# Scharr edge tokens, causal latent attention and sign-weight feed-forward for sixteen images

A Trainium2 kernel in raw Bass, and a series of changes to it. Each change is traced through the code, then its result is given.

The kernel handles 16 images in three software-pipelined phases, `front`, `attention` and `tail`, which every engine walks with `steps` (Pool has no `tail`). In `front`, `act` and `dve` form a gray image, `sp` stores it to `gray_dram` and reloads it as shifted bands in `rows`, and `pe` applies the Scharr filters, normalisation transposes and latent projections, while queries and keys are cut into bf16 parts in DRAM. `attention` reads those parts into `q_st` and `k_st`, finds row maxima, and adds them to the key-major scores through rows `KQ:KM`, where `k_st` holds ones. `tail` projects, normalises and applies the sign weights. Double-buffered slots are picked by `At`, and semaphores, mostly counted per image, order the engines and DMAs.

## The inputs

The reference program's inputs, by name, type and shape:

~~~text
x: float32 [16, 3, 256, 256]
L0_tok_scharr: float32 [2, 1, 3, 3]
L0_attn_W_dq: float32 [256, 64]
L0_attn_W_uq: float32 [64, 256]
L0_attn_W_dkv: float32 [256, 64]
L0_attn_W_uk: float32 [64, 256]
L0_attn_W_uv: float32 [64, 256]
L0_attn_W_o: float32 [256, 256]
L0_ffn_weight: float32 [256, 256]
~~~

## The kernel

This version passes the check below. Parts that the changes do not touch are left out, as marked.

~~~python
import concourse.bass as bass
from concourse import mybir
from contextlib import ExitStack
F32 = mybir.dt.float32
BF16 = mybir.dt.bfloat16
ALU = mybir.AluOpType
ACT = mybir.ActivationFunctionType
AX = mybir.AxisListType
P = 128
IMAGES = 16
CH = 3
S = 256
D = 256
T = S // P
DC = 64
H = 16
DK = D // H
GRAY = (0.2989, 0.587, 0.114)
EPS = 1e-5
TAPS = 3
FILTERS = 2
RB = 32
NB = S // RB
RI = RB + TAPS - 1
KC = TAPS * RI
W2 = D + 2
PARTS = 3
SLOTS = 2 * PARTS
SLOTS_OF_PART = (slice(0, 5, 4), slice(1, 6, 4), slice(2, 4))
PRODUCTS = 6
FROM_Q = ((0, 0), (1, 0), (0, 2))
FROM_K = ((4, 1), (4, 1), (3, 1))
KQ = PRODUCTS * DK
KM = KQ + PARTS
G = 4
NG = H // G
HALF = H // T
VW = 32
MASK = -3.0e38
SCALE = DK ** -0.5
def held(count):
    return max(count, 0) if isinstance(count, int) else count
class At:
    def __init__(self, j, u, off):
        self.n = 2 * j + (u + off)
        self.slot = (u + off) % 2
        self.turn = j + ((u + off) // 2 + 1)
        self.live = not isinstance(self.n, int) or 0 <= self.n < IMAGES
def steps(engine, step, ahead, behind, first=None, last=None):
    first = -ahead if first is None else first
    last = IMAGES - 1 + behind if last is None else last
    lo = (behind + 3) // 2 * 2
    hi = (IMAGES - ahead) // 2 * 2
    for k in range(first, lo):
        step(k // 2, k % 2)
    if last >= hi:
        with engine.Fori(lo // 2, hi // 2) as j:
            for u in range(2):
                step(j, u)
    for k in range(hi, last + 1):
        step(k // 2, k % 2)
def build(nc, x, scharr, w_dq, w_uq, w_dkv, w_uk, w_uv, w_o, w_ffn, out):
    gray_dram = nc.dram_tensor("gray_padded", [IMAGES, S + 2, W2], F32, kind="Internal").ap()
    parts_dram = nc.dram_tensor("qk_parts", [IMAGES, SLOTS, T, P, S], BF16, kind="Internal").ap()
    attn_dram = nc.dram_tensor("attn_scratch", [IMAGES, S, D], F32, kind="Internal").ap()
    with ExitStack() as ctx:
        def sb(name, shape, dt=F32):
            return ctx.enter_context(nc.sbuf_tensor(name, shape, dt))
        def sem(name):
            return ctx.enter_context(nc.semaphore(name))
# ... lines 71 to 84 left out
        bank = ctx.enter_context(nc.psum_tensor("bank", [P, 8, 512], F32))
        shared = sb("shared", [P, 8192])
        x_sb = shared[:, 0:2 * CH * T * D].rearrange("p (s c t w) -> p s c t w", s=2, c=CH, t=T)
        rows = shared[:, 4096:8192].rearrange("p (s b w) -> p s b w", s=2, b=NB)
        gray = sb("gray", [P, 2, T, W2])
        edge = sb("edge", [P, T, FILTERS, D])
        stats = sb("stats", [P, T, 6])
# ... lines 92 to 105 left out
        q_st = sb("q_st", [P, 2, H, S], BF16)
        k_st = sb("k_st", [P, 2, H, S], BF16)
        v_now = sb("v_now", [P, 2, T, H, VW])
        neg_max = sb("neg_max", [P, T, H])
# ... lines 110 to 134 left out
        ps_z = [bank[:, b, :].rearrange("p (t d) -> p t d", t=T) for b in (6, 7)]
        taps = neg_max[:, :, :].rearrange("p t h -> p (t h)")[:, 0:FILTERS * TAPS] \
            .rearrange("p (f y) -> p f y", f=FILTERS)
        diag = v_now[:, 0, 0, :, :].rearrange("p h d -> p (h d)")[:, 0:TAPS * RB] \
            .rearrange("p (y m) -> p y m", y=TAPS)
        zeros = v_now[:, 0, 1, :, :].rearrange("p h d -> p (h d)")[0:IMAGES, 0:W2]
        raw_q = v_now[:, 1, 0, :, :].rearrange("p h d -> p (h d)")[:, 0:D]
        raw_k = v_now[:, 1, 0, :, :].rearrange("p h d -> p (h d)")[:, D:2 * D]
# ... lines 143 to 150 left out
        zeroed = sem("zeroed")
        edges_out = sem("edges_out")
        cleared = sem("cleared")
        drawn = sem("drawn")
        padded = sem("padded")
        band_step = sem("band_step")
        band_ready = sem("band_ready")
        compared = sem("compared")
        signed = sem("signed")
        turned = sem("turned")
        up_ready = sem("up_ready")
        sign_ready = sem("sign_ready")
        ones_set = sem("ones_set")
        passed = [sem(f"passed{i}") for i in range(3)]
        x_in = [sem(f"x_in{i}") for i in range(2)]
        gray_out = [sem(f"gray_out{i}") for i in range(2)]
        rows_in = [sem(f"rows_in{i}") for i in range(2)]
        parts_out = [sem(f"parts_out{i}") for i in range(2)]
        bordered = sem("bordered")
        red_done = sem("red_done")
        green_done = sem("green_done")
        gray_done = sem("gray_done")
        filters_done = sem("filters_done")
        abs_done = sem("abs_done")
        h_done = sem("h_done")
# ... lines 176 to 210 left out
        recip_done = sem("recip_done")
        attn_done = sem("attn_done")
        attn_out = sem("attn_out")
        a_in = [sem(f"a_in{s}") for s in range(2)]
# ... lines 215 to 229 left out
        block = ctx.enter_context(nc.Block())
        @block.sync
        def _(sp):
            def load_x(a):
                sp.dma_start(x_sb[:, a.slot, :, :, :],
                             x[bass.ds(a.n, 1)].rearrange("a c (t p) w -> p (a c) t w", p=P)
                             ).then_inc(x_in[a.slot], 16)
            def front(j, u):
                later, ahead, done = At(j, u, 4), At(j, u, 2), At(j, u, -3)
                if done.live:
                    sp.wait_ge(part2_done, done.n + 1)
                    sp.sem_inc(passed[0])
                    sp.dma_start(parts_dram[bass.ds(done.n, 1)].rearrange("a c t p s -> p (a c t) s"),
                                 parts[:, done.slot, :, :, :].rearrange("p c t s -> p (c t) s")
                                 ).then_inc(parts_out[done.slot], 16)
                if ahead.live:
                    image = ahead.n * ((S + 2) * W2)
                    starts = [image + dx if isinstance(image, int) else sp.snap(image + dx)
                              for dx in range(TAPS)]
                    sp.wait_ge(gray_done, ahead.n + 1)
                    sp.sem_inc(passed[0])
                    sp.dma_start(gray_dram[bass.ds(ahead.n, 1), 1:S + 1, :]
                                 .rearrange("a (t p) w -> p (a t) w", p=P),
                                 gray[:, ahead.slot, :, :]).then_inc(gray_out[ahead.slot], 16)
                    if later.live:
                        load_x(later)
                    sp.wait_ge(filters_done, held(T * (ahead.n - 1)))
                    sp.sem_inc(passed[0])
                    sp.wait_ge(gray_out[ahead.slot], 16 * ahead.turn)
                    sp.sem_inc(passed[0])
                    if isinstance(ahead.n, int) and ahead.n < 2:
                        sp.wait_ge(edges_out, 32)
                        sp.wait_ge(padded, 3)
                    for dx in range(TAPS):
                        sp.dma_start(rows[dx * RI:(dx + 1) * RI, ahead.slot, :, :],
                                     bass.AP(gray_dram.tensor, starts[dx],
                                             [[W2, RI], [RB * W2, NB], [1, D]])
                                     ).then_inc(rows_in[ahead.slot], 16)
            block_of_slot = T * P * S
            def load_operands(a, hf):
                image = a.n * (SLOTS * block_of_slot)
                for st, pairs in ((q_st, FROM_Q), (k_st, FROM_K)):
                    for i, (first, stride) in enumerate(pairs):
                        start = image + (first * block_of_slot + hf * P * S)
                        start = start if isinstance(start, int) else sp.snap(start)
                        sp.dma_start(st[i * 2 * DK:(i + 1) * 2 * DK, a.slot, hf * HALF:(hf + 1) * HALF, :],
                                     bass.AP(parts_dram.tensor, start,
                                             [[stride * block_of_slot, 2], [HALF * S, DK], [1, HALF * S]])
                                     ).then_inc(st_in[a.slot][hf], 16)
            def rows_of_max(a, hf):
                sp.wait_ge(mt_copied, 2 * a.n + hf + 1)
                sp.sem_inc(passed[0])
                sp.dma_start(q_st[KQ:KM, a.slot, hf * HALF:(hf + 1) * HALF, :],
                             max_rows[:, :]).then_inc(row_in[hf], 16)
            def attention(j, u):
                ahead, here, done, past = At(j, u, 1), At(j, u, 0), At(j, u, -1), At(j, u, -2)
                if done.live:
                    rows_of_max(done, 1)
                if ahead.live and not (isinstance(ahead.n, int) and ahead.n < 1):
                    sp.wait_ge(k1_done, held(NG * (ahead.n - 2) + 2))
                    sp.sem_inc(passed[0])
                    load_operands(ahead, 0)
                if here.live:
                    rows_of_max(here, 0)
                if ahead.live and not (isinstance(ahead.n, int) and ahead.n < 1):
                    sp.wait_ge(k1_done, held(NG * (ahead.n - 1)))
                    sp.sem_inc(passed[0])
                    load_operands(ahead, 1)
                if past.live:
                    sp.wait_ge(attn_done, T * (past.n + 1))
                    sp.dma_start(attn_dram[bass.ds(past.n, 1)].rearrange("a (t p) d -> p (a t) d", p=P),
                                 attn[:, :, :]).then_inc(attn_out, 16)
            def tail(j, u):
                ahead, done = At(j, u, 2), At(j, u, -1)
                if ahead.live:
                    sp.wait_ge(at_done, held(ahead.n - 1))
                    if isinstance(ahead.n, int):
                        sp.wait_ge(attn_out, 16 * IMAGES if ahead.n >= 2 else 16 * (ahead.n + 3))
                    sp.dma_start(a_sb[:, ahead.slot, :, :],
                                 attn_dram[bass.ds(ahead.n, 1)].rearrange("a (t p) d -> p (a t) d", p=P)
                                 ).then_inc(a_in[ahead.slot], 16)
                if done.live:
                    sp.wait_ge(z_done, done.n + 1)
                    sp.dma_start(out[bass.ds(done.n, 1)].rearrange("a (t p) d -> p (a t) d", p=P),
                                 z[:, done.slot, :, :]).then_inc(z_out[done.slot], 16)
            LAST_X = IMAGES - 4
            load_x(At(0, 0, 0))
            load_x(At(0, 1, 0))
            sp.wait_ge(padded, 1)
            for dx in range(TAPS):
                sp.dma_start(taps[dx * RI:(dx + 1) * RI, :, :].unsqueeze(3),
                             bass.AP(scharr.tensor, scharr.offset + dx,
                                     [[0, RI], [TAPS * TAPS, FILTERS], [TAPS, TAPS], [1, 1]]),
                             allow_slow_non_contiguous=True).then_inc(taps_in, 16)
            sp.wait_ge(zeroed, 1)
            for row in (0, S + 1):
                sp.dma_start(gray_dram[:, row, :], zeros).then_inc(edges_out, 16)
            sp.dma_start(raw_q[0:DC, :], w_uq).then_inc(up_in, 16)
            sp.dma_start(raw_k[DC:2 * DC, :], w_uk).then_inc(up_in, 16)
            sp.dma_start(w_c[:, :, 0:DC], w_dq.rearrange("(t p) c -> p t c", p=P)).then_inc(weights_in, 16)
            sp.dma_start(w_c[:, :, DC:2 * DC], w_dkv.rearrange("(t p) c -> p t c", p=P)).then_inc(weights_in, 16)
            sp.dma_start(w_v[DC:2 * DC, :], w_uv).then_inc(weights_in, 16)
            sp.dma_start(raw_w, w_ffn.rearrange("(t p) i -> p t i", p=P)).then_inc(ffn_in, 16)
            sp.dma_start(w_out[:, :, :], w_o.rearrange("(t p) n -> p t n", p=P)).then_inc(weights_in, 16)
            steps(sp, front, 4, 3, first=-2, last=LAST_X)
            sp.wait_ge(parts_out[0], 16)
            load_operands(At(0, 0, 0), 0)
            load_operands(At(0, 0, 0), 1)
            for k in range(LAST_X + 1, IMAGES + 3):
                front(k // 2, k % 2)
            for s in range(2):
                sp.wait_ge(parts_out[s], 16 * IMAGES // 2)
            steps(sp, attention, 1, 2, first=0, last=IMAGES)
            for k in (-2, -1):
                tail(k // 2, k % 2)
            attention((IMAGES + 1) // 2, (IMAGES + 1) % 2)
            steps(sp, tail, 2, 1, first=0)
            sp.wait_ge(attn_out, 16 * IMAGES)
            for s in range(2):
                sp.wait_ge(z_out[s], 16 * IMAGES // 2)
        @block.gpsimd
        def _(pool):
            pool.memset(neg_max[:, :, :], 0.0).then_inc(padded, 1)
            for s in range(2):
                pool.wait_ge(padded, s + 1)
                pool.memset(rows[96:P, s, :, :], 0.0).then_inc(padded, 1)
            pool.wait_ge(padded, 3)
            pool.memset(v_now[:, 0, :, :, :], 0.0).then_inc(zeroed, 1)
            pool.memset(gray[:, :, :, 0:1], 0.0)
            pool.memset(gray[:, :, :, W2 - 1:W2], 0.0).then_inc(bordered, 1)
            pool.memset(ident[:, :], 0.0).then_inc(cleared, 1)
            pool.memset(ident_bf[:, :], 0.0).then_inc(cleared, 1)
            pool.memset(mask_qk[:, :, :], 0.0).then_inc(cleared, 1)
            pool.memset(mask_kq[:, :, :], 0.0).then_inc(cleared, 1)
            pool.memset(cap_kq[:, :], -MASK).then_inc(cleared, 1)
            pool.wait_ge(cleared, 5)
            pool.memset(k_st[KQ:KM, :, :, :], 1.0).then_inc(ones_set, 1)
            pool.wait_ge(ones_set, 1)
            pool.wait_ge(zeroed, 1)
            for dx in range(TAPS):
                if dx:
                    pool.wait_ge(drawn, dx)
                pool.affine_select(out=diag, in_=diag, compare_op=ALU.not_equal, fill=1.0,
                                   base=-dx * RI, pattern=[[-1, TAPS], [-1, RB]],
                                   channel_multiplier=1).then_inc(drawn, 1)
            pool.wait_ge(cleared, 5)
            for m in (ident, ident_bf):
                pool.affine_select(out=m[:, :], in_=m[:, :], compare_op=ALU.not_equal, fill=1.0, base=0,
                                   pattern=[[-1, P]], channel_multiplier=1).then_inc(drawn, 1)
            pool.affine_select(out=mask_qk[:, :, :], in_=mask_qk[:, :, :], compare_op=ALU.is_ge, fill=MASK,
                               base=0, pattern=[[0, G], [-1, P]], channel_multiplier=1).then_inc(drawn, 1)
            pool.affine_select(out=mask_kq[:, :, :], in_=mask_kq[:, :, :], compare_op=ALU.is_ge, fill=MASK,
                               base=0, pattern=[[0, 2], [1, P]], channel_multiplier=-1).then_inc(drawn, 1)
            pool.affine_select(out=cap_kq[:, :], in_=cap_kq[:, :], compare_op=ALU.is_ge, fill=MASK,
                               base=0, pattern=[[1, P]], channel_multiplier=-1).then_inc(drawn, 1)
            def front(j, u):
                done = At(j, u, -2)
                if done.live:
                    pool.wait_ge(part1_done, done.n + 1)
                    pool.tensor_tensor(parts[:, done.slot, SLOTS_OF_PART[2], :, :], rest[:, :, :, :],
                                       parts[:, done.slot, SLOTS_OF_PART[1], :, :],
                                       ALU.subtract).then_inc(part2_done, 1)
            def cut_max(a, hf):
                k = 2 * a.n + hf + 1
                heads = slice(hf * HALF, (hf + 1) * HALF)
                pool.wait_ge(max_hi_done, NG * a.n + 2 * hf + 2)
                pool.wait_ge(max_lo_done, NG * a.n + 2 * hf + 2)
                pool.wait_ge(mt_done, held(k - 1))
                pool.sem_inc(passed[1])
                pool.tensor_copy(max_parts[:, :, 0, :], neg_max[:, :, heads]).then_inc(cut[0], 1)
                pool.wait_ge(cut[0], k)
                pool.tensor_tensor(max_rest[:, :, :], neg_max[:, :, heads], max_parts[:, :, 0, :],
                                   ALU.subtract).then_inc(cut[1], 1)
                pool.wait_ge(cut[1], k)
                pool.sem_inc(passed[1])
                pool.tensor_copy(max_parts[:, :, 1, :], max_rest[:, :, :]).then_inc(cut[2], 1)
                pool.wait_ge(cut[2], k)
                pool.tensor_tensor(max_parts[:, :, 2, :], max_rest[:, :, :], max_parts[:, :, 1, :],
                                   ALU.subtract).then_inc(cut[3], 1)
            def attention(j, u):
                here, done = At(j, u, 0), At(j, u, -1)
                if done.live:
                    cut_max(done, 1)
                if here.live:
                    cut_max(here, 0)
                    pool.wait_ge(o_done, held(NG * (here.n - 1)))
                    pool.sem_inc(passed[1])
                    for t in range(T):
                        last = pool.tensor_copy(v_now[:, here.slot, t, :, 0:DK],
                                                v_all[:, bass.ds(here.n, 1), t, :]
                                                .rearrange("p a (h d) -> p (a h) d", d=DK))
                    last.then_inc(v_ready, 1)
            steps(pool, front, 0, 2)
            pool.wait_ge(band_ready, 1)
            pool.wait_ge(up_ready, 1)
            pool.wait_ge(edges_out, 32)
            pool.memset(v_now[:, :, :, :, DK:VW], 1.0).then_inc(ones_set, 1)
            pool.wait_ge(v_copied, IMAGES)
            pool.wait_ge(ones_set, 2)
            steps(pool, attention, 0, 1)
        @block.scalar
        def _(act):
            def front(j, u):
                ahead, here, done, past = At(j, u, 2), At(j, u, 0), At(j, u, -1), At(j, u, -2)
                if here.live:
                    for t in range(T):
                        act.wait_ge(filters_done, T * here.n + t + 1)
                        act.wait_ge(h_done, held(T * (here.n - 1) + t + 1))
                        nc.scalar.activation(edge[:, t, :, :], ps_edge[:, t, :, :], ACT.Abs).then_inc(abs_done, 1)
                if done.live:
                    act.wait_ge(xt_done, done.n + 1)
                    nc.scalar.copy(xn_t[:, :, :], ps_xt).then_inc(xt_copied, 1)
                if ahead.live:
                    act.wait_ge(x_in[ahead.slot], 16 * ahead.turn)
                    act.wait_ge(gray_out[ahead.slot], held(16 * (ahead.turn - 1)))
                    nc.scalar.activation(gray[:, ahead.slot, :, 1:D + 1], x_sb[:, ahead.slot, 0, :, :],
                                         ACT.Copy, scale=GRAY[0]).then_inc(red_done, 1)
                if here.live:
                    act.wait_ge(var_done, here.n + 1)
                    nc.scalar.activation(std[:, :], var[:, :], ACT.Sqrt).then_inc(std_done, 1)
                if past.live:
                    act.wait_ge(qk_done, past.n + 1)
                    act.wait_ge(parts_out[past.slot], held(16 * (past.turn - 1)))
                    nc.scalar.copy(parts[:, past.slot, SLOTS_OF_PART[0], :, :], ps_qk[:, :, :, :]
                                   ).then_inc(part0_done, 1)
                if done.live:
                    act.wait_ge(c_done, done.n + 1)
                    act.wait_ge(v_done, held(done.n - 1))
                    nc.scalar.copy(c_t[:, done.slot, :], ps_c).then_inc(c_copied, 1)
                if past.live:
                    act.wait_ge(v_done, past.n + 1)
                    nc.scalar.copy(v_all[:, bass.ds(past.n, 1), :, :].rearrange("p a t d -> p (a t) d"),
                                   ps_v).then_inc(v_copied, 1)
            def copy_max_rows(a, hf):
                act.wait_ge(mt_done, 2 * a.n + hf + 1)
                if hf:
                    act.wait_ge(row_in[0], 16 * (a.n + 1))
                else:
                    act.wait_ge(row_in[1], held(16 * a.n))
                nc.scalar.copy(max_rows[:, :], ps_mt[0:PARTS * HALF, 0:S]).then_inc(mt_copied, 1)
            def attention(j, u):
                here, done, past = At(j, u, 0), At(j, u, -1), At(j, u, -2)
                for g in range(NG):
                    at = NG * done.n + g
                    if done.live:
                        act.wait_ge(k0_done, at + 1)
                        act.wait_ge(o_done, held(at - NG + 1))
                        nc.scalar.activation(probs[:, g, :, 0:S], ps_k0, ACT.Exp,
                                             scale=SCALE).then_inc(exp0_done, 1)
                    if g == 0 and done.live:
                        copy_max_rows(done, 1)
                    if g == 2 and here.live:
                        copy_max_rows(here, 0)
                    if done.live:
                        act.wait_ge(capped, at + 1)
                        nc.scalar.activation(probs[:, g, :, S:S + P], ps_k1, ACT.Exp,
                                             scale=SCALE).then_inc(exp1_done, 1)
                    late = done if g >= 2 else past
                    if late.live:
                        lg = (g - 2) % NG
# ... lines 490 to 493 left out
            def tail(j, u):
                ahead, here, done = At(j, u, 1), At(j, u, 0), At(j, u, -1)
                if done.live:
                    act.wait_ge(yt_done, done.n + 1)
# ... lines 498 to 506 left out
            act.wait_ge(bordered, 1)
            steps(act, front, 2, 2)
            act.wait_ge(gray_done, IMAGES)
            act.wait_ge(filters_done, T * IMAGES)
            steps(act, attention, 0, 2)
            act.wait_ge(sign_ready, 1)
            steps(act, tail, 1, 1)
        @block.vector
        def _(dve):
# ... lines 516 to 518 left out
            def make_band():
                dve.wait_ge(taps_in, 3 * 16)
                dve.wait_ge(drawn, TAPS)
                done = 0
                for f in range(FILTERS):
                    nc.vector.tensor_scalar(band[:, f, :], diag[:, 0, :], taps[:, f, 0:1], None,
                                            ALU.mult).then_inc(band_step, 1)
                    done += 1
                    for dy in range(1, TAPS):
                        dve.wait_ge(band_step, done)
                        nc.vector.scalar_tensor_tensor(band[:, f, :], diag[:, dy, :], taps[:, f, dy:dy + 1],
# ... lines 530 to 534 left out
            def make_weights():
# ... lines 536 to 546 left out
                nc.vector.tensor_scalar(w_sign[:, :, :], ps_w, -1.0, None, ALU.mult).then_inc(sign_ready, 1)
            def front(j, u):
                ahead, here, past = At(j, u, 2), At(j, u, 0), At(j, u, -2)
                if here.live:
                    for t in range(T):
                        dve.wait_ge(abs_done, T * here.n + t + 1)
                        nc.vector.tensor_tensor(
                            h_all[:, bass.ds(here.n, 1), t, :].rearrange("p a d -> p (a d)"),
                            edge[:, t, 0, :], edge[:, t, 1, :], ALU.add).then_inc(h_done, 1)
                    for t in range(T):
                        dve.wait_ge(h_done, T * here.n + t + 1)
                        dve.sem_inc(passed[2])
                        nc.vector.bn_stats(stats[:, t, :], h_all[:, bass.ds(here.n, 1), t, :]
                                           .rearrange("p a d -> p (a d)")).then_inc(stats_done, 1)
                    for t in range(T):
                        dve.wait_ge(stats_done, T * here.n + t + 1)
                        dve.sem_inc(passed[2])
                        nc.vector.bn_aggr(mv[:, t, :], stats[:, t, :]).then_inc(mv_done, 1)
                    dve.wait_ge(mv_done, T * (here.n + 1))
                    nc.vector.tensor_scalar(var[:, :], mv[:, :, 1], EPS, None, ALU.add).then_inc(var_done, 1)
                if ahead.live:
                    g = gray[:, ahead.slot, :, 1:D + 1]
                    dve.wait_ge(red_done, ahead.n + 1)
                    nc.vector.scalar_tensor_tensor(g, x_sb[:, ahead.slot, 1, :, :], GRAY[1], g,
                                                   ALU.mult, ALU.add).then_inc(green_done, 1)
                    dve.wait_ge(green_done, ahead.n + 1)
                    nc.vector.scalar_tensor_tensor(g, x_sb[:, ahead.slot, 2, :, :], GRAY[2], g,
                                                   ALU.mult, ALU.add).then_inc(gray_done, 1)
                if here.live:
                    dve.wait_ge(std_done, here.n + 1)
                    nc.vector.reciprocal(rstd[:, :], std[:, :]).then_inc(rstd_done, 1)
                    dve.wait_ge(rstd_done, here.n + 1)
                    dve.wait_ge(xt_done, held(here.n))
                    for t in range(T):
                        nc.vector.tensor_scalar(xn[:, t, :], h_all[:, bass.ds(here.n, 1), t, :]
                                                .rearrange("p a d -> p (a d)"),
                                                mv[:, t, 0:1], rstd[:, t:t + 1],
                                                ALU.subtract, ALU.mult).then_inc(xn_done, 1)
                if past.live:
                    p0, p1 = (parts[:, past.slot, s, :, :] for s in SLOTS_OF_PART[:2])
                    dve.wait_ge(part0_done, past.n + 1)
                    dve.wait_ge(part2_done, held(past.n))
                    nc.vector.tensor_tensor(rest[:, :, :, :], ps_qk[:, :, :, :], p0,
                                            ALU.subtract).then_inc(rest_done, 1)
                    dve.wait_ge(rest_done, past.n + 1)
                    nc.vector.tensor_copy(p1, rest[:, :, :, :]).then_inc(part1_done, 1)
            def normalize(a, t):
                k = T * a.n + t + 1
                o = ps_m.rearrange("p (h d) -> p h d", d=VW)
                dve.wait_ge(ot_done, k)
                nc.vector.reciprocal(recip[:, t, :], o[:, :, DK]).then_inc(recip_done, 1)
                dve.wait_ge(recip_done, k)
                dve.wait_ge(attn_out, held(16 * a.n))
                nc.vector.tensor_tensor(attn[:, t, :].rearrange("p (h d) -> p h d", d=DK), o[:, :, 0:DK],
                                        recip[:, t, :].unsqueeze(2).to_broadcast([P, H, DK]),
                                        ALU.mult).then_inc(attn_done, 1)
            def attention(j, u):
                here, done, past = At(j, u, 0), At(j, u, -1), At(j, u, -2)
# ... lines 605 to 626 left out
            def tail(j, u):
# ... lines 628 to 652 left out
                if done.live:
                    dve.wait_ge(ffn_done, done.n + 1)
                    dve.wait_ge(z_out[done.slot], held(16 * (done.turn - 1)))
                    nc.vector.tensor_tensor(z[:, done.slot, :, :], ps_z[done.slot],
                                            y[:, done.slot, :, :], ALU.add).then_inc(z_done, 1)
            def front_step(j, u):
                front(j, u)
                if isinstance(j, int) and 2 * j + u == -2:
                    make_band()
                if isinstance(j, int) and 2 * j + u == -1:
                    make_weights()
            steps(dve, front_step, 2, 2)
            dve.wait_ge(drawn, TAPS + 5)
            steps(dve, attention, 0, 2)
            steps(dve, tail, 0, 1)
        @block.tensor
        def _(pe):
            def turn(dst, src, done):
                for c in range(T):
                    for t in range(T):
                        last = nc.tensor.transpose(dst[:, c, t * P:(t + 1) * P],
                                                   src[:, t, c * P:(c + 1) * P], ident[:, :])
                last.then_inc(done, 1)
            def filters(here, t):
                for f in range(FILTERS):
                    for b in range(P // RB):
                        last = nc.tensor.matmul(ps_edge[b * RB:(b + 1) * RB, t, f, :], band[:, f, :],
                                                rows[:, here.slot, t * (P // RB) + b, :],
                                                start=True, stop=True)
                last.then_inc(filters_done, 1)
            def front(j, u):
                here, done, past = At(j, u, 0), At(j, u, -1), At(j, u, -2)
                if here.live:
                    pe.wait_ge(rows_in[here.slot], 3 * 16 * here.turn)
                    for t in range(T):
                        pe.wait_ge(abs_done, held(T * (here.n - 1) + t + 1))
                        filters(here, t)
                if done.live:
                    pe.wait_ge(xn_done, T * (done.n + 1))
                    pe.wait_ge(xt_copied, held(done.n))
                    turn(ps_xt, xn, xt_done)
                if past.live:
                    pe.wait_ge(c_copied, past.n + 1)
                    pe.wait_ge(rest_done, held(past.n))
                    for i, w in enumerate((w_q, w_k)):
                        for t in range(T):
                            last = nc.tensor.matmul(ps_qk[:, i, t, :],
                                                    w[:, t, :, :].rearrange("p d h -> p (d h)"),
                                                    c_t[:, past.slot, :], start=True, stop=True)
                    last.then_inc(qk_done, 1)
                if done.live:
                    pe.wait_ge(xt_copied, done.n + 1)
                    for c in range(T):
                        last = nc.tensor.matmul(ps_c, w_c[:, c, :], xn_t[:, c, :],
                                                start=(c == 0), stop=(c == T - 1))
                    last.then_inc(c_done, 1)
                if past.live:
                    pe.wait_ge(v_copied, held(past.n))
                    for t in range(T):
                        last = nc.tensor.matmul(ps_v[:, t, :], c_t[:, past.slot, t * P:(t + 1) * P], w_v[:, :],
                                                start=True, stop=True)
                    last.then_inc(v_done, 1)
            two = G // 2
            def hi_scores(a, g):
# ... lines 717 to 719 left out
                if g % 2 == 0:
                    pe.wait_ge(st_in[a.slot][g // 2], PRODUCTS * 16 * a.turn)
                pe.wait_ge(max_hi_done, held(at))
                for b in range(2):
# ... lines 724 to 731 left out
            def lo_scores(a, g):
                q = q_st[0:KQ, a.slot, :, :]
                k = k_st[0:KQ, a.slot, :, :]
                pe.wait_ge(max_lo_done, held(NG * a.n + g))
                for i in range(G):
                    hh = g * G + i
                    nc.tensor.matmul(ps_lo[:, i, :], q[:, hh, 0:P], k[:, hh, 0:P],
                                     start=(i == 0), stop=False, skip_group_check=True)
                nc.tensor.matmul(ps_lo[:, :, :], ident_bf[:, :], mask_qk[:, :, :], start=False, stop=True,
                                 skip_group_check=True).then_inc(lo_done, 1)
# ... lines 742 to 763 left out
            def values(a, g):
# ... lines 765 to 769 left out
                for i in range(G):
                    nc.tensor.matmul(ps_o[i * VW:(i + 1) * VW, :], v_now[:, a.slot, 0, g * G + i, :],
                                     probs[:, g, i, 0:S], start=True, stop=False, skip_group_check=True)
                for i in range(G):
                    last = nc.tensor.matmul(ps_o[i * VW:(i + 1) * VW, P:S], v_now[:, a.slot, 1, g * G + i, :],
                                            probs[:, g, i, S:S + P], start=False, stop=True,
                                            skip_group_check=True)
                last.then_inc(o_done, 1)
            def turn_max(a, hf):
                pe.wait_ge(cut[3], 2 * a.n + hf + 1)
                pe.wait_ge(mt_copied, held(2 * a.n + hf))
                for t in range(T):
                    last = nc.tensor.transpose(ps_mt[0:PARTS * HALF, t * P:(t + 1) * P],
                                               max_parts[:, t, :, :].rearrange("p c h -> p (c h)"),
                                               ident_bf[:, :])
                last.then_inc(mt_done, 1)
            def turn_output(a, t):
                for g in range(NG):
                    last = nc.tensor.transpose(ps_m[:, g * P:(g + 1) * P],
                                               o_un[:, a.slot, g, t * P:(t + 1) * P], ident[:, :])
                last.then_inc(ot_done, 1)
            def attention(j, u):
                here, done, past = At(j, u, 0), At(j, u, -1), At(j, u, -2)
                for g in range(NG):
                    if here.live:
                        hi_scores(here, g)
                        lo_scores(here, g)
                    if done.live:
                        key_scores(done, g)
                    if g == 0 and done.live:
                        pe.wait_ge(attn_done, held(T * (done.n - 1)))
                        turn_max(done, 1)
                    if g == 2 and here.live:
                        turn_max(here, 0)
                    if g == 3 and past.live:
                        pe.wait_ge(attn_done, T * past.n + 1)
                        turn_output(past, 1)
                    late = done if g >= 2 else past
                    if late.live:
                        values(late, (g - 2) % NG)
                    if g == 2 and past.live:
                        pe.wait_ge(mt_copied, 2 * (past.n + 2) + 1 if here.live else 2 * IMAGES)
                        pe.wait_ge(attn_done, held(T * past.n))
                        pe.wait_ge(o_copied, NG * (past.n + 1))
                        turn_output(past, 0)
            def product(dst, src_t, w, done):
                for t in range(T):
                    for c in range(T):
                        last = nc.tensor.matmul(dst[:, t, :], src_t[:, c, t * P:(t + 1) * P], w[:, c, :],
                                                start=(c == 0), stop=(c == T - 1))
                last.then_inc(done, 1)
            def tail(j, u):
                ahead, here, done = At(j, u, 1), At(j, u, 0), At(j, u, -1)
                if here.live:
                    pe.wait_ge(at_copied, here.n + 1)
                    pe.wait_ge(y_done, held(here.n - 1))
                    product(ps_y[here.slot], a_t, w_out, proj_done)
                if done.live:
                    pe.wait_ge(yn_done, T * (done.n + 1))
                    pe.wait_ge(yt_copied, held(done.n - 1))
                    turn(ps_yt[done.slot], yn, yt_done)
                if ahead.live:
                    pe.wait_ge(a_in[ahead.slot], 16 * ahead.turn)
                    pe.wait_ge(at_copied, held(ahead.n - 1))
                    turn(ps_at[ahead.slot], a_sb[:, ahead.slot, :, :], at_done)
                if done.live:
                    pe.wait_ge(yt_copied, done.n + 1)
                    pe.wait_ge(z_done, held(done.n - 1))
                    if isinstance(done.n, int) and done.n == 0:
                        pe.wait_ge(attn_done, T * IMAGES)
                    product(ps_z[done.slot], yn_t, w_sign, ffn_done)
            pe.wait_ge(drawn, TAPS + 5)
            pe.wait_ge(band_ready, 1)
            pe.wait_ge(compared, 2)
            turn(ps_w, signs, turned)
            pe.wait_ge(up_ready, 1)
            pe.wait_ge(weights_in, 4 * 16)
            steps(pe, front, 0, 2)
            pe.wait_ge(xt_copied, IMAGES)
            pe.wait_ge(abs_done, T * IMAGES)
            pe.wait_ge(c_copied, IMAGES)
            pe.wait_ge(ones_set, 1)
            pe.wait_ge(rest_done, IMAGES)
            pe.wait_ge(v_copied, IMAGES)
            pe.wait_ge(sign_ready, 1)
            steps(pe, attention, 0, 2)
            pe.wait_ge(max_lo_done, NG * IMAGES)
            pe.wait_ge(exp1_done, NG * IMAGES)
            pe.wait_ge(o_copied, NG * IMAGES)
            steps(pe, tail, 1, 1)
_INS = ['x', 'L0_tok_scharr', 'L0_attn_W_dq', 'L0_attn_W_uq', 'L0_attn_W_dkv', 'L0_attn_W_uk',
        'L0_attn_W_uv', 'L0_attn_W_o', 'L0_ffn_weight']
def kernel(**inputs):
    import numpy as _np
    import concourse.bacc as _bacc
    from concourse import mybir as _mybir
    from concourse.bass_utils import run_bass_kernel_spmd as _run
    nc = _bacc.Bacc("TRN2", target_bir_lowering=False, num_devices=1)
    arrays, args = {}, []
    for name in _INS:
        a = _np.ascontiguousarray(inputs[name])
        arrays[f"in_{name}"] = a
        args.append(nc.dram_tensor(f"in_{name}", a.shape, _mybir.dt.from_np(a.dtype), kind="ExternalInput").ap())
    out = nc.dram_tensor("out_dram", (IMAGES, S, D), F32, kind="ExternalOutput").ap()
# ... lines 874 to 877 left out
~~~

## The check

Each version is built for the chip and then run in the instruction-level simulator with its race detector on. The run must end, and the outputs must be finite and agree with the reference within bounds. A version can fail by a data race (a PSUM bank conflict among them), a semaphore race, a deadlock, NaN or inf, wrong values, a read of memory that it has not written, or a refusal by the build. The simulator fills memory that was never written with NaN and refuses most reads of bytes that still belong to an earlier tile.

## Change 1, to the kernel above

~~~diff
--- before.py
+++ after.py
@@ -424,6 +424,8 @@
             pool.wait_ge(up_ready, 1)
             pool.wait_ge(edges_out, 32)
             pool.memset(v_now[:, :, :, :, DK:VW], 1.0).then_inc(ones_set, 1)
+            pool.wait_ge(ones_set, 1)
+            pool.memset(k_st[KQ:KM, :, :, :], 1.0).then_inc(ones_set, 1)
             pool.wait_ge(v_copied, IMAGES)
             pool.wait_ge(ones_set, 2)
             steps(pool, attention, 0, 1)
@@ -471,6 +473,8 @@
                 here, done, past = At(j, u, 0), At(j, u, -1), At(j, u, -2)
                 for g in range(NG):
                     at = NG * done.n + g
+                    if g == 3 and here.live:
+                        copy_max_rows(here, 0)
                     if done.live:
                         act.wait_ge(k0_done, at + 1)
                         act.wait_ge(o_done, held(at - NG + 1))
~~~

On `pool`, a second memset of `k_st[KQ:KM]` incrementing `ones_set` follows the `v_now` ones memset, and on `act`, `attention` gains a `copy_max_rows(here, 0)` call at `g == 3`. Two things are to be checked: whether `mt_copied` rises exactly once per `turn_max`, as its waiters count, and whether the tensor engine's reads of `k_st[KQ:KM]` are ordered after the new memset.

In `attention` on `act`, the call under `if g == 2 and here.live:` and the new one under `if g == 3 and here.live:` both run `copy_max_rows(here, 0)`, while `turn_max(here, 0)` runs once. Each copy adds 1 to `mt_copied`, so the repeated copy of image 0 brings it to 2, the value at which `rows_of_max` sends half 1. That count is wrong, but it is met later: the first `mt_done` needs `cut[3]`, which `pool` raises in steps behind the new memset.

The preamble's memset of `k_st[KQ:KM]` already left `ones_set` at 1. So `pe.wait_ge(ones_set, 1)` proves nothing about the new memset, and the new `pool.wait_ge(ones_set, 1)` passes while the `v_now` memset still runs. That memset covers 128 partitions, so Q7 core 6 writes 96 to 111. The new one starts at `KQ` = 96, and the cores count from the start partition, so core 0 writes in that group. The Trainium skill (GPSIMD Engine Reference) says consecutive Pool instructions are no barrier between cores. Two cores write in the same group of sixteen partitions unordered, though in different tensors: a data race.

Verdict: it fails with a data race.

Result: the version failed with a data race.

~~~text
RaceCondition: Serialization hazard (Pool instruction with Q7 core 6 writing SBUF partitions 96-111 then Pool instruction with Q7 core 0 writing SBUF partitions 96-111): the earlier instruction is Pool instruction #42 and engine Pool is only synchronized with Pool instructions through #40 when the current instruction issues; two Q7 cores both reading, or both writing, the same 16 SBUF partitions at the same time can corrupt data and hang the Pool engine (seen on trn2 hardware). Make the Pool engine wait for the earlier instruction's completion before it issues the current one.
Earlier instruction:
I-770 :  PL Memset wait:S[edges_out]>=32 out=[dt.float32@v_now_set+16:[[2048, 128], [32, 64], [1, 16]]] mode=Const constant=1065353216  update:S[ones_set]++1
Current instruction:
[cut]
~~~

## Change 2, to the kernel above

This one passes the check and is taken as given; a later change starts from it.

~~~diff
--- before.py
+++ after.py
@@ -161,7 +161,7 @@
         up_ready = sem("up_ready")
         sign_ready = sem("sign_ready")
         ones_set = sem("ones_set")
-        passed = [sem(f"passed{i}") for i in range(3)]
+        passed = [sem(f"passed{i}") for i in range(4)]
         x_in = [sem(f"x_in{i}") for i in range(2)]
         gray_out = [sem(f"gray_out{i}") for i in range(2)]
         rows_in = [sem(f"rows_in{i}") for i in range(2)]
~~~

## Change 3, on top of change 2

~~~diff
--- before.py
+++ after.py
@@ -243,28 +243,13 @@
                                  parts[:, done.slot, :, :, :].rearrange("p c t s -> p (c t) s")
                                  ).then_inc(parts_out[done.slot], 16)
                 if ahead.live:
-                    image = ahead.n * ((S + 2) * W2)
-                    starts = [image + dx if isinstance(image, int) else sp.snap(image + dx)
-                              for dx in range(TAPS)]
                     sp.wait_ge(gray_done, ahead.n + 1)
                     sp.sem_inc(passed[0])
                     sp.dma_start(gray_dram[bass.ds(ahead.n, 1), 1:S + 1, :]
                                  .rearrange("a (t p) w -> p (a t) w", p=P),
                                  gray[:, ahead.slot, :, :]).then_inc(gray_out[ahead.slot], 16)
-                    if later.live:
-                        load_x(later)
-                    sp.wait_ge(filters_done, held(T * (ahead.n - 1)))
-                    sp.sem_inc(passed[0])
-                    sp.wait_ge(gray_out[ahead.slot], 16 * ahead.turn)
-                    sp.sem_inc(passed[0])
-                    if isinstance(ahead.n, int) and ahead.n < 2:
-                        sp.wait_ge(edges_out, 32)
-                        sp.wait_ge(padded, 3)
-                    for dx in range(TAPS):
-                        sp.dma_start(rows[dx * RI:(dx + 1) * RI, ahead.slot, :, :],
-                                     bass.AP(gray_dram.tensor, starts[dx],
-                                             [[W2, RI], [RB * W2, NB], [1, D]])
-                                     ).then_inc(rows_in[ahead.slot], 16)
+                if later.live:
+                    load_x(later)
             block_of_slot = T * P * S
             def load_operands(a, hf):
                 image = a.n * (SLOTS * block_of_slot)
@@ -324,6 +309,7 @@
             sp.wait_ge(zeroed, 1)
             for row in (0, S + 1):
                 sp.dma_start(gray_dram[:, row, :], zeros).then_inc(edges_out, 16)
+            front(-1, 0)
             sp.dma_start(raw_q[0:DC, :], w_uq).then_inc(up_in, 16)
             sp.dma_start(raw_k[DC:2 * DC, :], w_uk).then_inc(up_in, 16)
             sp.dma_start(w_c[:, :, 0:DC], w_dq.rearrange("(t p) c -> p t c", p=P)).then_inc(weights_in, 16)
@@ -362,9 +348,6 @@
             pool.memset(mask_qk[:, :, :], 0.0).then_inc(cleared, 1)
             pool.memset(mask_kq[:, :, :], 0.0).then_inc(cleared, 1)
             pool.memset(cap_kq[:, :], -MASK).then_inc(cleared, 1)
-            pool.wait_ge(cleared, 5)
-            pool.memset(k_st[KQ:KM, :, :, :], 1.0).then_inc(ones_set, 1)
-            pool.wait_ge(ones_set, 1)
             pool.wait_ge(zeroed, 1)
             for dx in range(TAPS):
                 if dx:
@@ -382,6 +365,9 @@
                                base=0, pattern=[[0, 2], [1, P]], channel_multiplier=-1).then_inc(drawn, 1)
             pool.affine_select(out=cap_kq[:, :], in_=cap_kq[:, :], compare_op=ALU.is_ge, fill=MASK,
                                base=0, pattern=[[1, P]], channel_multiplier=-1).then_inc(drawn, 1)
+            pool.wait_ge(drawn, TAPS + 5)
+            pool.memset(k_st[KQ:KM, :, :, :], 1.0).then_inc(ones_set, 1)
+            pool.wait_ge(ones_set, 1)
             def front(j, u):
                 done = At(j, u, -2)
                 if done.live:
@@ -429,6 +415,22 @@
             steps(pool, attention, 0, 1)
         @block.scalar
         def _(act):
+            def load_rows(a):
+                image = a.n * ((S + 2) * W2)
+                starts = [image + dx if isinstance(image, int) else act.snap(image + dx)
+                          for dx in range(TAPS)]
+                act.wait_ge(filters_done, held(T * (a.n - 1)))
+                act.sem_inc(passed[3])
+                act.wait_ge(gray_out[a.slot], 16 * a.turn)
+                act.sem_inc(passed[3])
+                if isinstance(a.n, int) and a.n < 2:
+                    act.wait_ge(edges_out, 32)
+                    act.wait_ge(padded, 3)
+                for dx in range(TAPS):
+                    act.dma_start(rows[dx * RI:(dx + 1) * RI, a.slot, :, :],
+                                  bass.AP(gray_dram.tensor, starts[dx],
+                                          [[W2, RI], [RB * W2, NB], [1, D]])
+                                  ).then_inc(rows_in[a.slot], 16)
             def front(j, u):
                 ahead, here, done, past = At(j, u, 2), At(j, u, 0), At(j, u, -1), At(j, u, -2)
                 if here.live:
@@ -460,6 +462,10 @@
                     act.wait_ge(v_done, past.n + 1)
                     nc.scalar.copy(v_all[:, bass.ds(past.n, 1), :, :].rearrange("p a t d -> p (a t) d"),
                                    ps_v).then_inc(v_copied, 1)
+                if ahead.live and not (isinstance(ahead.n, int) and ahead.n == 0):
+                    if isinstance(ahead.n, int) and ahead.n == 1:
+                        load_rows(At(0, 0, 0))
+                    load_rows(ahead)
             def copy_max_rows(a, hf):
                 act.wait_ge(mt_done, 2 * a.n + hf + 1)
                 if hf:
~~~

The loads of `rows` move from `sp` to a new `load_rows` on `act`, `front(-1, 0)` is called on `sp` before the weight loads, and the `k_st` ones memset moves after the mask draws. Two things are to be checked: whether each `sp` `front` step runs once, so `gray_out` and `x_in` match their turns, and whether `load_rows` waits only on work that can finish meanwhile.

The added `front(-1, 0)` is step k = -2, and `steps(sp, front, 4, 3, first=-2, last=LAST_X)` also begins at k = -2. That step therefore runs twice: image 0 is stored to `gray_dram` twice and image 2 is loaded twice. `gray_out[0]` and `x_in[0]` each run 16 ahead of their turns.

In step k, `load_rows` waits for `filters_done` at T(k+1), which `act` has already seen in that step, and for a store fed by `red_done`, also raised earlier in that step. It can finish. At k = -1, `load_rows(At(0, 0, 0))` passes `gray_out[0]` at 16 through the first store and starts reading image 0 from `gray_dram`.

On `sp` only weight-load starts stand between the two runs, and the second run waits for `gray_done` at 1, already met. Its store rewrites image 0 on the SP queue while the ACT queue reads it, with no wait on `rows_in[0]`: a data race. The extra 16 also releases the rows of image 2 at 32 too early. The repeated `load_x` is a further fault, but it stands behind the store.

Verdict: it fails with a data race.

Result: the version failed with a data race.

~~~text
RaceCondition: Single-core race (core 0)
WRITE(gray_padded) without proper synchronization with prior op READ(gray_padded) that updates rows_in0 to 16, but this WRITE only waited on rows_in0 >= 0. Both are SDMA packets (numbered per (queue, engine) ring, over the whole run, in the order their producers registered them): prior is packets on HWDGE queue of Activation (qActDynamicHW) engines 0,1 (#0 on engine 0); current is packets on HWDGE queue of SP (qSPDynamicHW) engines 0,1,2,3,4,5,6,7,8,9,10,11,12,13,14,15 (#16 on engine 0): different DMA queues, and nothing but a waited semaphore orders packets across queues. Remedy: wait the ear [cut]
[cut]
~~~

## Change 4, to the kernel above

~~~diff
--- before.py
+++ after.py
@@ -236,6 +236,7 @@
                              ).then_inc(x_in[a.slot], 16)
             def front(j, u):
                 later, ahead, done = At(j, u, 4), At(j, u, 2), At(j, u, -3)
+                first = isinstance(ahead.n, int) and ahead.n == 0
                 if done.live:
                     sp.wait_ge(part2_done, done.n + 1)
                     sp.sem_inc(passed[0])
@@ -251,7 +252,7 @@
                     sp.dma_start(gray_dram[bass.ds(ahead.n, 1), 1:S + 1, :]
                                  .rearrange("a (t p) w -> p (a t) w", p=P),
                                  gray[:, ahead.slot, :, :]).then_inc(gray_out[ahead.slot], 16)
-                    if later.live:
+                    if later.live and not first:
                         load_x(later)
                     sp.wait_ge(filters_done, held(T * (ahead.n - 1)))
                     sp.sem_inc(passed[0])
@@ -265,6 +266,8 @@
                                      bass.AP(gray_dram.tensor, starts[dx],
                                              [[W2, RI], [RB * W2, NB], [1, D]])
                                      ).then_inc(rows_in[ahead.slot], 16)
+                if first:
+                    load_x(later)
             block_of_slot = T * P * S
             def load_operands(a, hf):
                 image = a.n * (SLOTS * block_of_slot)
@@ -324,6 +327,7 @@
             sp.wait_ge(zeroed, 1)
             for row in (0, S + 1):
                 sp.dma_start(gray_dram[:, row, :], zeros).then_inc(edges_out, 16)
+            front(-1, 0)
             sp.dma_start(raw_q[0:DC, :], w_uq).then_inc(up_in, 16)
             sp.dma_start(raw_k[DC:2 * DC, :], w_uk).then_inc(up_in, 16)
             sp.dma_start(w_c[:, :, 0:DC], w_dq.rearrange("(t p) c -> p t c", p=P)).then_inc(weights_in, 16)
@@ -331,7 +335,7 @@
             sp.dma_start(w_v[DC:2 * DC, :], w_uv).then_inc(weights_in, 16)
             sp.dma_start(raw_w, w_ffn.rearrange("(t p) i -> p t i", p=P)).then_inc(ffn_in, 16)
             sp.dma_start(w_out[:, :, :], w_o.rearrange("(t p) n -> p t n", p=P)).then_inc(weights_in, 16)
-            steps(sp, front, 4, 3, first=-2, last=LAST_X)
+            steps(sp, front, 4, 3, first=-1, last=LAST_X)
             sp.wait_ge(parts_out[0], 16)
             load_operands(At(0, 0, 0), 0)
             load_operands(At(0, 0, 0), 1)
@@ -362,9 +366,6 @@
             pool.memset(mask_qk[:, :, :], 0.0).then_inc(cleared, 1)
             pool.memset(mask_kq[:, :, :], 0.0).then_inc(cleared, 1)
             pool.memset(cap_kq[:, :], -MASK).then_inc(cleared, 1)
-            pool.wait_ge(cleared, 5)
-            pool.memset(k_st[KQ:KM, :, :, :], 1.0).then_inc(ones_set, 1)
-            pool.wait_ge(ones_set, 1)
             pool.wait_ge(zeroed, 1)
             for dx in range(TAPS):
                 if dx:
@@ -382,6 +383,9 @@
                                base=0, pattern=[[0, 2], [1, P]], channel_multiplier=-1).then_inc(drawn, 1)
             pool.affine_select(out=cap_kq[:, :], in_=cap_kq[:, :], compare_op=ALU.is_ge, fill=MASK,
                                base=0, pattern=[[1, P]], channel_multiplier=-1).then_inc(drawn, 1)
+            pool.wait_ge(drawn, TAPS + 5)
+            pool.memset(k_st[KQ:KM, :, :, :], 1.0).then_inc(ones_set, 1)
+            pool.wait_ge(ones_set, 1)
             def front(j, u):
                 done = At(j, u, -2)
                 if done.live:
~~~

On `sp`, `front(-1, 0)` is issued before the weight loads with its `load_x` last, `steps` starts at -1, and the `k_st` ones memset on `pool` moves after the mask draws. Two things are to be checked: whether every wait in the early `front(-1, 0)` is met without the weight loads behind it, and whether `ones_set` still orders the moved memset before reads of `k_st[KQ:KM]`.

In step k = -2, `ahead` is image 0, slot 0, turn 1. Its waits are `gray_done` at 1, `filters_done` at `held(-2)` = 0, `gray_out[0]` at 16, `edges_out` at 32 and `padded` at 3. `front_step` on `dve` runs `front` before `make_band` and `make_weights`, and `act` scales image 0 after `bordered` and `x_in[0]` at 16, whose load is already issued. `gray_out[0]` is the step's own store, both edge stores stand just in front, and Pool's first three memsets raise `padded` to 3. None of these needs a weight load. `steps` then begins at -1, and `not first` leaves image 2 one load, issued after `gray_done` freed its slot.

The moved memset is the only one on `k_st[KQ:KM]`, and it makes the first increment of `ones_set`; the `v_now` memset comes after `steps(pool, front, 0, 2)`. So `pool.wait_ge(ones_set, 1)` really holds Pool until it finishes, and `pool.wait_ge(drawn, TAPS + 5)` covers 3 + 2 + 3 draws before it. `pe.wait_ge(ones_set, 1)` stands ahead of `steps(pe, attention, 0, 2)`, so the reads follow the write.

Verdict: it passes the check.

Result: the version passed the check.

## Change 5, to the kernel above

~~~diff
--- before.py
+++ after.py
@@ -835,8 +835,6 @@
                 if done.live:
                     pe.wait_ge(yt_copied, done.n + 1)
                     pe.wait_ge(z_done, held(done.n - 1))
-                    if isinstance(done.n, int) and done.n == 0:
-                        pe.wait_ge(attn_done, T * IMAGES)
                     product(ps_z[done.slot], yn_t, w_sign, ffn_done)
             pe.wait_ge(drawn, TAPS + 5)
             pe.wait_ge(band_ready, 1)
@@ -848,7 +846,7 @@
             pe.wait_ge(xt_copied, IMAGES)
             pe.wait_ge(abs_done, T * IMAGES)
             pe.wait_ge(c_copied, IMAGES)
-            pe.wait_ge(ones_set, 1)
+            pe.wait_ge(ones_set, 2)
             pe.wait_ge(rest_done, IMAGES)
             pe.wait_ge(v_copied, IMAGES)
             pe.wait_ge(sign_ready, 1)
@@ -856,6 +854,7 @@
             pe.wait_ge(max_lo_done, NG * IMAGES)
             pe.wait_ge(exp1_done, NG * IMAGES)
             pe.wait_ge(o_copied, NG * IMAGES)
+            pe.wait_ge(attn_done, T * IMAGES)
             steps(pe, tail, 1, 1)
 _INS = ['x', 'L0_tok_scharr', 'L0_attn_W_dq', 'L0_attn_W_uq', 'L0_attn_W_dkv', 'L0_attn_W_uk',
         'L0_attn_W_uv', 'L0_attn_W_o', 'L0_ffn_weight']
~~~

The tensor engine's wait for all of `attn_done` moves from inside `tail` to just before the tail steps, and its wait on `ones_set` before attention rises from 1 to 2. Two things are to be checked: whether `attn_done` can reach `T * IMAGES` before any tensor-engine `tail` work is issued, and whether `ones_set` can reach 2 before any tensor-engine `attention` work.

`normalize(a, t)` raises `attn_done` after waiting for `ot_done` at `T * a.n + t + 1`, its own `recip_done`, and `attn_out` at 16·`a.n`. The last `attention` step on `pe`, k = 17, has `past.n` = 15 and itself waits for `attn_done` at 31 before `turn_output(past, 1)` raises `ot_done` to 32. The one increment still missing needs that and `attn_out` at 240. `sp` issues the store of image 14 at its step 16; the two early `tail` calls behind it wait for `at_done` at 0. So 32 is reached with no `tail` work from `pe`. The wait now stands earlier in the same program, so `product(ps_z[done.slot], ...)` stays behind it.

`ones_set` reaches 2 with the `v_now` memset, which Pool issues after its `front` steps and after `band_ready` and `up_ready` at 1 and `edges_out` at 32. `pe` has already passed the first two waits, and `sp` issues the edge stores before its steps. Pool's `front` needs `part1_done` up to 16, which rests on `qk_done` from `pe` steps already issued. Pool's waits on attention work come after this memset, so no circle forms.

Verdict: it passes the check.

Result: the version passed the check.

## Change 6, on top of change 4

~~~diff
--- before.py
+++ after.py
@@ -161,7 +161,7 @@
         up_ready = sem("up_ready")
         sign_ready = sem("sign_ready")
         ones_set = sem("ones_set")
-        passed = [sem(f"passed{i}") for i in range(3)]
+        passed = [sem(f"passed{i}") for i in range(4)]
         x_in = [sem(f"x_in{i}") for i in range(2)]
         gray_out = [sem(f"gray_out{i}") for i in range(2)]
         rows_in = [sem(f"rows_in{i}") for i in range(2)]
@@ -236,7 +236,6 @@
                              ).then_inc(x_in[a.slot], 16)
             def front(j, u):
                 later, ahead, done = At(j, u, 4), At(j, u, 2), At(j, u, -3)
-                first = isinstance(ahead.n, int) and ahead.n == 0
                 if done.live:
                     sp.wait_ge(part2_done, done.n + 1)
                     sp.sem_inc(passed[0])
@@ -244,29 +243,12 @@
                                  parts[:, done.slot, :, :, :].rearrange("p c t s -> p (c t) s")
                                  ).then_inc(parts_out[done.slot], 16)
                 if ahead.live:
-                    image = ahead.n * ((S + 2) * W2)
-                    starts = [image + dx if isinstance(image, int) else sp.snap(image + dx)
-                              for dx in range(TAPS)]
                     sp.wait_ge(gray_done, ahead.n + 1)
                     sp.sem_inc(passed[0])
                     sp.dma_start(gray_dram[bass.ds(ahead.n, 1), 1:S + 1, :]
                                  .rearrange("a (t p) w -> p (a t) w", p=P),
                                  gray[:, ahead.slot, :, :]).then_inc(gray_out[ahead.slot], 16)
-                    if later.live and not first:
-                        load_x(later)
-                    sp.wait_ge(filters_done, held(T * (ahead.n - 1)))
-                    sp.sem_inc(passed[0])
-                    sp.wait_ge(gray_out[ahead.slot], 16 * ahead.turn)
-                    sp.sem_inc(passed[0])
-                    if isinstance(ahead.n, int) and ahead.n < 2:
-                        sp.wait_ge(edges_out, 32)
-                        sp.wait_ge(padded, 3)
-                    for dx in range(TAPS):
-                        sp.dma_start(rows[dx * RI:(dx + 1) * RI, ahead.slot, :, :],
-                                     bass.AP(gray_dram.tensor, starts[dx],
-                                             [[W2, RI], [RB * W2, NB], [1, D]])
-                                     ).then_inc(rows_in[ahead.slot], 16)
-                if first:
+                if later.live:
                     load_x(later)
             block_of_slot = T * P * S
             def load_operands(a, hf):
@@ -315,7 +297,7 @@
                     sp.wait_ge(z_done, done.n + 1)
                     sp.dma_start(out[bass.ds(done.n, 1)].rearrange("a (t p) d -> p (a t) d", p=P),
                                  z[:, done.slot, :, :]).then_inc(z_out[done.slot], 16)
-            LAST_X = IMAGES - 4
+            LAST_X = IMAGES - 3
             load_x(At(0, 0, 0))
             load_x(At(0, 1, 0))
             sp.wait_ge(padded, 1)
@@ -433,6 +415,22 @@
             steps(pool, attention, 0, 1)
         @block.scalar
         def _(act):
+            def load_rows(a):
+                image = a.n * ((S + 2) * W2)
+                starts = [image + dx if isinstance(image, int) else act.snap(image + dx)
+                          for dx in range(TAPS)]
+                act.wait_ge(filters_done, held(T * (a.n - 1)))
+                act.sem_inc(passed[3])
+                act.wait_ge(gray_out[a.slot], 16 * a.turn)
+                act.sem_inc(passed[3])
+                if isinstance(a.n, int) and a.n < 2:
+                    act.wait_ge(edges_out, 32)
+                    act.wait_ge(padded, 3)
+                for dx in range(TAPS):
+                    act.dma_start(rows[dx * RI:(dx + 1) * RI, a.slot, :, :],
+                                  bass.AP(gray_dram.tensor, starts[dx],
+                                          [[W2, RI], [RB * W2, NB], [1, D]])
+                                  ).then_inc(rows_in[a.slot], 16)
             def front(j, u):
                 ahead, here, done, past = At(j, u, 2), At(j, u, 0), At(j, u, -1), At(j, u, -2)
                 if here.live:
@@ -464,6 +462,10 @@
                     act.wait_ge(v_done, past.n + 1)
                     nc.scalar.copy(v_all[:, bass.ds(past.n, 1), :, :].rearrange("p a t d -> p (a t) d"),
                                    ps_v).then_inc(v_copied, 1)
+                if ahead.live and not (isinstance(ahead.n, int) and ahead.n == 0):
+                    if isinstance(ahead.n, int) and ahead.n == 1:
+                        load_rows(At(0, 0, 0))
+                    load_rows(ahead)
             def copy_max_rows(a, hf):
                 act.wait_ge(mt_done, 2 * a.n + hf + 1)
                 if hf:
~~~

The loads of `rows` move from `sp` to a new `load_rows` at the end of `front` on `act`, and `LAST_X` becomes `IMAGES - 3`. Two things are to be checked: whether the `filters_done` and `gray_out` waits in `load_rows` can be met while `act` is held there, and whether every `sp` `front` step still runs exactly once around the new `LAST_X`.

In step k, `act` handles image k as `here` and calls `load_rows` for image k+2. The `filters_done` wait is T(k+1), the value `act` already passed before the second `Abs` of that step; for images 0 and 1 it is 0. It also proves that image k, the last user of the same `rows` slot, has been filtered. The `gray_out` wait needs the store by `sp` in its step k, hence `gray_done` at k+3. `dve` reaches that from `abs_done` and `red_done`, both raised earlier in the same `act` step. The other wait in that `sp` step, `part2_done` at k-2, rests on `part0_done` from `act` step k-1. At k = -1, image 0's store comes from the early `front(-1, 0)` and image 1's from `sp` step -1. Nothing waited for stands behind the held `act`.

On `sp` the early call is k = -2. `steps` runs -1 to 5, then 6 to 11 in the `Fori`, then 12 and 13, since `LAST_X` is 13. `range(LAST_X + 1, IMAGES + 3)` runs 14 to 18. Each step occurs once, so every store and load meets its turn.

Verdict: it passes the check.

Result: the version passed the check.

## Change 7, on top of change 4

~~~diff
--- before.py
+++ after.py
@@ -252,7 +252,7 @@
                     sp.dma_start(gray_dram[bass.ds(ahead.n, 1), 1:S + 1, :]
                                  .rearrange("a (t p) w -> p (a t) w", p=P),
                                  gray[:, ahead.slot, :, :]).then_inc(gray_out[ahead.slot], 16)
-                    if later.live and not first:
+                    if later.live:
                         load_x(later)
                     sp.wait_ge(filters_done, held(T * (ahead.n - 1)))
                     sp.sem_inc(passed[0])
~~~

In `front` on `sp`, the condition on the `load_x(later)` call after the gray store becomes `later.live` alone, while the call under `if first:` stays. Two things are to be checked: whether each image is loaded once, so that `x_in[0]` matches the turns `act` waits for, and whether no load writes an `x_sb` slot while `act` or `dve` reads it.

In the early `front(-1, 0)`, `ahead.n` is the integer 0, so `first` is true, and `later` is image 2 in slot 0. `later.live` alone now lets the call after the gray store run, and `if first:` runs `load_x(later)` again. Image 2 is loaded twice, so `x_in[0]` goes 16, 32, 48 where its turns give 16, 32. `act` waits for 48 before image 4, so the duplicate releases it before image 4 has landed.

The readers of image 0 are covered, because `gray_done` at 1 is waited for before either load. Between the two loads `sp` waits for `filters_done` at 0, `gray_out[0]` at 16, `edges_out` and `padded`, none of which tells that the first load has landed. The Trainium skill (DMA: Bandwidth & Descriptors) says that a shared queue and engine do not order two DMAs' writes; only the completion count does.

So two unordered DMAs write the same slot of `x_sb`, a data race. It comes before any read of image 2: that `act` step first needs filters from `pe`, which waits for `weights_in`, loaded behind this step.

Verdict: it fails with a data race.

Result: the version failed with a data race.

~~~text
RaceCondition: Single-core race (core 0)
WRITE(shared) without proper synchronization with prior op WRITE(shared) that updates x_in0 to 32, but this WRITE only waited on x_in0 >= 16. Both are SDMA packets (numbered per (queue, engine) ring, over the whole run, in the order their producers registered them): prior is packets on HWDGE queue of SP (qSPDynamicHW) engines 0,1,2,3,4,5,6,7,8,9,10,11,12,13,14,15 (#8 on engine 0); current is packets on HWDGE queue of SP (qSPDynamicHW) engines 0,1,2,3,4,5,6,7,8,9,10,11,12,13,14,15 (#12 on engine 0): same ring (engine 0), but no packet from #8 up to (not including) #12 carries DMB or WB, and a b [cut]
[cut]
~~~
